# A change to a kernel

A Trainium2 kernel in Tile. Each change is traced through the code before it is run; then its result is given, and at the end why.

## The inputs

The reference program's inputs, by name, type and shape:

~~~text
L0_attn_x: float32 [2, 1024, 512]
L0_attn_wq: float32 [512, 512]
L0_attn_bq: float32 [512]
L0_attn_wk: float32 [512, 512]
L0_attn_bk: float32 [512]
L0_attn_wv: float32 [512, 512]
L0_attn_bv: float32 [512]
L0_attn_wo: float32 [512, 512]
L0_attn_bo: float32 [512]
L0_ffn_W_router: float32 [512, 8]
L0_ffn_W_gate: float32 [512, 1376]
L0_ffn_W_up: float32 [512, 1376]
L0_ffn_W_down: float32 [1376, 512]
L0_ffn_sA_gate: float32 [512, 8]
L0_ffn_sB_gate: float32 [8, 1376]
L0_ffn_sA_up: float32 [512, 8]
L0_ffn_sB_up: float32 [8, 1376]
L0_ffn_sA_down: float32 [1376, 8]
L0_ffn_sB_down: float32 [8, 512]
L0_ffn_A_gate: float32 [8, 512, 8]
L0_ffn_B_gate: float32 [8, 8, 1376]
L0_ffn_A_up: float32 [8, 512, 8]
L0_ffn_B_up: float32 [8, 8, 1376]
L0_ffn_A_down: float32 [8, 1376, 8]
L0_ffn_B_down: float32 [8, 8, 512]
L0_ffn_expert_bias: float32 [8]
~~~

## The kernel

This version passes the check below. Parts that the changes do not touch are left out, as marked.

~~~python
from contextlib import ExitStack
from itertools import cycle
import concourse.bass as bass
import concourse.tile as tile
from concourse import mybir
from concourse.bass import ts
from concourse.masks import make_identity
from concourse._compat import with_exitstack
F32 = mybir.dt.float32
AF = mybir.ActivationFunctionType
ALU = mybir.AluOpType
AX = mybir.AxisListType
P = 128
# ... lines 14 to 41 left out
):
    nc = tc.nc
    PSUM = bass.MemoryType.PSUM
# ... lines 45 to 47 left out
    NT, D = x.shape
    DFF = w_gate.shape[1]
    E = w_router.shape[1]
    LR = a_gate.shape[1]
    RANK = LR // (E + 1)
    ER = E * RANK
    SCALE = 1.0 / RANK
    DK = D // N_HEADS
    HPC = P // DK
    NC = D // P
    NTILE = NT // P
    TB = 512
    TPB = TB // P
    NBATCH = 2
    TPBATCH = NTILE // NBATCH
    BT = NT // NBATCH
    FULL = DFF // P
    NP = FULL // 2
    REST = DFF - FULL * P
    RC = slice(FULL * P, DFF)
    SG = P // 32
    HD = D // 2
    UT = TB // 2
# ... lines 71 to 76 stand in the diff
        return stack.enter_context(tc.tile_pool(name=name, bufs=bufs, reuse_waits="tile", **k))
    const = pool(ctx, "const")
    dram = ctx.enter_context(tc.tile_pool(name="dram", bufs=1, space=DRAM))
    slots = pool(ctx, "slots")
    def slot(k, shape, name):
        return slots.tile([P, *shape], F32, tag=f"s{k}", name=name)
    h_dram = [[dram.tile([2, P, 4, UT], F32, name=f"h_dram{b}_{j}") for j in range(NP)] for b in range(NBATCH)]
    r_dram = [dram.tile([2, REST, 2, UT], F32, name=f"r_dram{b}") for b in range(NBATCH)]
    q_dram = [[dram.tile([2, P, 4, UT], F32, name=f"q_dram{b}_{j}") for j in range(NPQ)] for b in range(NBATCH)]
    kvo_dram = [dram.tile([P, NC, D], F32, name=f"kvo_dram{b}") for b in range(NBATCH)]
    ffn_stack = ExitStack()
    ffn = pool(ffn_stack, "ffn")
    xnT = [[slot(2 * b + i, [2, BT], f"xnT{b}_{i}") for i in range(2)] for b in range(NBATCH)]
    def xt(b, c, cols):
        return xnT[b][c // 2][:, c % 2, cols]
    p2_stack = ExitStack()
    p2 = pool(p2_stack, "p2")
    p2w = pool(p2_stack, "p2w", bufs=2)
    p1_stack = ExitStack()
    p1 = pool(p1_stack, "p1", side="right")
    p1w = pool(p1_stack, "p1w", bufs=2, side="right")
    ident = const.tile([P, P], F32, name="ident")
# ... lines 99 to 107 stand in the diff
    nc.scalar.dma_start(out=wk_sb[:, :, D:], in_=by_chunk(w_router))
    bk_sb = p1.tile([P, D], F32, name="bk_sb")
    nc.scalar.dma_start(out=bk_sb, in_=bk.partition_broadcast(P))
    for c in range(NC):
        nc.sync.dma_start(out=wk_sb[:, c, 0:D], in_=wkT[ts(c, P), :])
# ... lines 113 to 123 stand in the diff
    with nc.allow_non_contiguous_dma("one column for each chunk"):
        nc.sync.dma_start(out=bv_sb, in_=bv.rearrange("(c p) -> p c", p=P))
    bq_sb = p2.tile([P, NC], F32, name="bq_sb")
    nc.sync.dma_start(out=bq_sb, in_=bq)
    n_sa = 2 * NC + FULL + 1
    n_sat = (n_sa + SG - 1) // SG
    sat = const.tile([P, n_sat, P], F32, name="sat")
    sa = p1.tile([P, n_sat * SG, 32], F32, name="sa")
    ones = p1.tile([P, P], F32, name="ones")
    nc.gpsimd.memset(ones, 1.0)
    ksd = []
    for b in range(NBATCH):
        t = p2.tile([P, 2, NC, 32], F32, name=f"ksd{b}")
        nc.gpsimd.memset(t, 0.0)
        ksd.append(t)
    nc.gpsimd.memset(sa, 0.0)
    agu_sb = p2.tile([P, NC, 2 * ER], F32, name="agu_sb")
    def gather_factors():
        for i in range(2):
            nc.gpsimd.tensor_copy(sa[:, i * NC : (i + 1) * NC, 0:RANK], a_in[:, :, i, ER:LR])
            nc.gpsimd.tensor_copy(agu_sb[:, :, i * ER : (i + 1) * ER], a_in[:, :, i, 0:ER])
        nc.gpsimd.tensor_copy(sa[:, 2 * NC : 2 * NC + FULL, 0:RANK], ad_sb[:, 0:FULL, ER:LR])
        nc.gpsimd.tensor_copy(sa[0:REST, 2 * NC + FULL, 0:RANK], ad_sb[0:REST, FULL, ER:LR])
    before = p2.tile([P, E, E], F32, name="before")
    nc.gpsimd.memset(before, 0.0)
    for e in range(1, E):
        nc.gpsimd.memset(before[:, e, 0:e], 1.0)
    spread = p2.tile([P, 2, P], F32, name="spread")
    def make_spread():
        for c in range(SG):
            rows = slice(c * 32, (c + 1) * 32)
            for g in range(2):
                nc.gpsimd.tensor_copy(
                    spread[rows, g, :].rearrange("p (h k) -> p h k", k=DK),
                    ident[rows, :]
# ... lines 159 to 175 stand in the diff
        for i in range(first, first + n):
            st = p1w.tile([P, nc.vector.BN_STATS_DIM], F32, tag="st", name=f"st{i}")
# ... lines 178 to 259 stand in the diff
                nc.vector.tensor_copy(
# ... lines 261 to 266 stand in the diff
            )
        def values(self):
            self.kvd = p1.tile([P, NC, P], F32, tag="kvd", name=f"kvd{self.b}")
            nc.gpsimd.memset(self.kvd, 0.0)
            pv = self.bank(f"pv{self.b}", [P, NC, P])
            for c in range(NC):
                for m in range(NC):
                    nc.tensor.matmul(
                        pv[:, c, :], wv_sb[:, m, ts(c, P)], self.gt[:, m, ts(c, P)], start=(m == 0), stop=(m == NC - 1)
                    )
            for h in range(HPC):
                rows = slice(h * DK, (h + 1) * DK)
                nc.vector.tensor_add(self.kvd[rows, :, rows], self.ksr[rows, :, rows], pv[rows, :, rows])
        def outputs(self, chunks):
            for c in chunks:
                po = self.bank(f"pko{self.b}_{c}")
                nc.tensor.matmul(po, self.kvd[:, c, :], wo_sb[:, c, :], start=True, stop=True)
                nc.scalar.copy(self.gt[:, c, :], po)
            if chunks[-1] == NC - 1:
                nc.sync.dma_start(out=kvo_dram[self.b], in_=self.gt)
    def shared_factors(i):
        pa = bank(f"psa{i}")
# ... lines 289 to 292 left out
    def route(n):
        sc = p2.tile([P, TPB, E], F32, tag="sc", name=f"sc{n}")
        nc.scalar.activation(sc, lg[n], AF.Sigmoid)
        bi = p2.tile([P, TPB, E], F32, tag="bi", name=f"bi{n}")
        nc.vector.tensor_add(bi, sc, eb_sb.unsqueeze(1).to_broadcast([P, TPB, E]))
        sh = [P, TPB, E, E]
        bj = bi.unsqueeze(2).to_broadcast(sh)
        be = bi.unsqueeze(3).to_broadcast(sh)
        gt = p2.tile(sh, F32, tag="gt", name=f"gt{n}")
        nc.vector.tensor_tensor(gt, bj, be, ALU.is_gt)
        eq = p2.tile(sh, F32, tag="eq", name=f"eq{n}")
        nc.vector.tensor_tensor(eq, bj, be, ALU.is_equal)
        nc.vector.tensor_mul(eq, eq, before.unsqueeze(1).to_broadcast(sh))
        nc.vector.tensor_add(gt, gt, eq)
        rank = p2.tile([P, TPB, E], F32, tag="rank", name=f"rank{n}")
        nc.vector.tensor_reduce(rank, gt, AX.X, ALU.add)
        ws = p2.tile([P, TPB, E], F32, name=f"ws{n}")
        nc.vector.scalar_tensor_tensor(ws, rank, TOP_K - 0.5, sc, ALU.is_lt, ALU.mult)
        sm = p2.tile([P, TPB], F32, tag="sm", name=f"sm{n}")
        nc.vector.tensor_reduce(sm, ws, AX.X, ALU.add)
        nc.vector.tensor_scalar_add(sm, sm, DIV_EPS)
        nc.vector.reciprocal(sm, sm)
        nc.vector.tensor_scalar_mul(sm, sm, SCALE)
        nc.vector.tensor_mul(ws, ws, sm.unsqueeze(2).to_broadcast([P, TPB, E]))
        return ws
    def spread_weights(n):
        wx = p2.tile([P, TPB, 2, ER], F32, tag="wx", name=f"wx{n}", bufs=2)
        for t in range(TPB):
            nc.gpsimd.tensor_copy(
                wx[:, t, :, :].rearrange("p i (e r) -> p i e r", r=RANK),
                ws[n][:, t, :].unsqueeze(1).unsqueeze(3).to_broadcast([P, 2, E, RANK]),
            )
        return wx
    def weights_across(n, wx):
        pw = bank(f"pw{n}")
        for t in range(TPB):
            nc.tensor.transpose(pw[:, ts(t, P)], wx[:, t, :, :].rearrange("p i r -> p (i r)"), ident)
# ... lines 330 to 352 stand in the diff
        t = slot(8, [4, 2, HD], "wq_sums")
        a = wq_sb.rearrange("p (k2 k) (m2 m) -> p k2 k m2 m", k=2, m=HD)
        a11, a12, a21, a22 = (a[:, k2, :, m2, :] for m2 in range(2) for k2 in range(2))
        wqs.extend((None, a11, a12, t[:, 3], a22, t[:, 0], t[:, 1], t[:, 2]))
        nc.vector.tensor_add(t[:, 0], a21, a22)
        yield
        nc.vector.tensor_sub(t[:, 1], t[:, 0], a11)
        yield
        nc.vector.tensor_sub(t[:, 2], a11, a21)
# ... lines 362 to 439 stand in the diff
        for c in range(NPQ):
            if b == 0:
                for k in (c, c + NPQ):
                    for g in range(2):
                        q[k, g] = p2w.tile([P, TB], F32, tag=f"qt{k}{g}", name=f"qt{k}{g}", bufs=1)
            else:
                t = slot(4 + c, [4, TB], f"qt1_{c}")
                for i, k in enumerate((c, c + NPQ)):
                    for g in range(2):
                        q[k, g] = t[:, 2 * i + g, :]
        qt.update({(b, k, g): v for (k, g), v in q.items()})
        two = range(NPQ)
        def product(p, banks, start=True):
            for c in two:
                for k in range(2):
                    nc.tensor.matmul(
                        banks[c], wqs[p][:, k, ts(c, P)], tsum[b][p][:, k, :], start=(start and k == 0),
                        stop=(k == 1), skip_group_check=True,
                    )
        def elu(k, g, src=None):
            v = q[k, g]
            src = v if src is None else src
            eq = p2w.tile([P, TB], F32, tag="tmp", name=f"eq{b}_{k}_{g}", bufs=3)
            nc.vector.tensor_scalar(eq, src, bq_sb[:, k : k + 1], 0.0, ALU.add, ALU.min)
            nc.scalar.activation(v, src, AF.Relu, bias=bq_sb[:, k : k + 1])
            nc.scalar.activation(eq, eq, AF.Exp)
            later(lambda: nc.vector.tensor_add(v, v, eq))
        def hook(name):
            for f in hooks.get(name, ()):
                f()
        def pair(name):
            return [bank(f"{name}{b}_{c}") for c in two]
        p2 = pair("pqx")
        product(2, p2)
        hook("P2")
        up = pair("pqu")
        product(1, up)
        for c in two:
# ... lines 478 to 496 stand in the diff
        for c in two:
            nc.vector.tensor_add(u4[c], u4[c], low[c])
        for c in two:
            elu(c + NPQ, 1)
        hook("P7")
        product(3, up, start=False)
        flush()
        for c in two:
            elu(c, 1, up[c])
        hook("P3")
        product(4, low, start=False)
        flush()
        for c in two:
            nc.vector.tensor_add(u2[c], u2[c], low[c])
        for c in two:
            elu(c + NPQ, 0)
        flush()
        hook("P4")
    pending = []
    def later(f):
        pending.append(f)
    def flush():
        while pending:
            pending.pop(0)()
    def low_rank_in(n):
        b, g = divmod(n, 2)
        cols = ts(g, TB)
# ... lines 524 to 528 left out
    def denominators(b):
# ... lines 530 to 535 left out
        den = ffn.tile([P, TB], F32, tag="den", name=f"den{b}")
# ... lines 537 to 556 left out
    def load_weights(j):
        ws = []
# ... lines 559 to 574 left out
        for i, w in enumerate((b_gate, b_up)):
            for k in range(SG):
                nc.sync.dma_start(
                    out=sb[k * 32 : k * 32 + RANK, i, :, :],
                    in_=w[ER:LR, 0 : 2 * NP * P].rearrange("r (h n) -> r h n", h=2)[:, :, ts(j, P)],
                )
        wsum[j] = (ws, sb)
    def fold_pe(j, i, tags=()):
        sb = wsum[j][1]
        pf = []
        for k in range(NC):
            rows = slice(k * 32, k * 32 + RANK)
            name = f"pf{i}_{j}_{k}"
            pf.append(spare_bank(tags[k], name) if tags else bank(name))
            nc.tensor.matmul(pf[k][:, 0 : 2 * P], sat[rows, i, :], sb[rows, i, :, :], start=True, stop=True)
        return pf
    def fold_adds(j, i, pf):
        t = wsum[j][0][i]
        v = t.rearrange("p s (k m) -> p s k m", m=P)
        for k in range(NC):
            at = v[:, k // 2 : k // 2 + 7 : 6, k % 2, :]
            nc.vector.tensor_add(at, at, pf[k][:, 0 : 2 * P].rearrange("p (h m) -> p h m", h=2))
    def fold_sums(j, i):
        t = wsum[j][0][i]
        nc.vector.tensor_add(t[:, S1, :], t[:, A21, :], t[:, A22, :])
        nc.vector.tensor_sub(t[:, S3, :], t[:, A11, :], t[:, A21, :])
# ... lines 601 to 618 stand in the diff
        shared_factors(i)
    p1_stack.close()
    tsp = pool(ctx, "tsp", side="right")
    load_weights(0)
    wx = [spread_weights(n) for n in range(2)]
    for n in range(2):
# ... lines 625 to 635 stand in the diff
            fold_sums(j, i)
        return f
    RA = P // 2
    RB = REST - RA
    def rest_cols(i):
        return slice(i * RA, (i + 1) * RA), slice(P + i * RB, P + (i + 1) * RB)
    def rest_weights():
        both = slot(7, [8, 2 * P], "w_rest").rearrange("p s n -> p (s n)")
        wide = P + 2 * RB
        t = both[:, 0 : NC * wide].rearrange("p (c n) -> p c n", n=wide)
        sb = both[:, NC * wide : (NC + 1) * wide].rearrange("p (i n) -> p i n", i=2)
        bd = both[0 : 2 * ER, (NC + 1) * wide : (NC + 2) * wide]
        nc.gpsimd.memset(bd, 0.0)
        for i, (w, bw) in enumerate(((w_gate, b_gate), (w_up, b_up))):
            rows = slice(i * ER, (i + 1) * ER)
            for at, f in zip(rest_cols(i), (slice(FULL * P, FULL * P + RA), slice(FULL * P + RA, DFF))):
                nc.sync.dma_start(out=t[:, :, at], in_=by_chunk(w)[:, :, f])
                nc.gpsimd.tensor_copy(bd[rows, at], bgu_sb[rows, f])
            for k in range(SG):
                nc.sync.dma_start(out=sb[k * 32 : k * 32 + RANK, i, :], in_=bw[ER:LR, RC])
        return t, sb, bd
    def fold_rest(i):
        t, sb, _ = w_rest
# ... lines 659 to 666 left out
    def rest(b, between=(None, None)):
        t, _, bd = w_rest
        spare = [f"qt{k}{g}" for k in range(NC) for g in range(2)]
        blk = [ts(g, TB) for g in range(2)]
        def gated_rows(ps, first, n, g, dst):
            h, v = (
                p2w.tile([P, TB], F32, tag=spare.pop(0), name=f"{n_}{b}_{g}_{dst.start}", bufs=1) for n_ in ("hr", "ur")
# ... lines 674 to 684 left out
        ps = bank(f"pr{b}_2")
# ... lines 686 to 696 left out
        for g in range(2):
            ps = bank(f"pr{b}_{g}")
# ... lines 699 to 723 left out
    TH = TB // 2
    def sums_of_four(eng, src, to):
        b11, b12 = src[:, :, 0, 0:TH], src[:, :, 0, TH:TB]
        b21, b22 = src[:, :, 1, 0:TH], src[:, :, 1, TH:TB]
# ... lines 728 to 741 left out
    def token_sums_1(eng, b):
        t = xnT[b][0][:, :, TB:BT].rearrange("p k (h n) -> p k h n", n=TH)
        b11, b21 = tsum[b][1][:, 0], tsum[b][1][:, 1]
# ... lines 745 to 750 left out
    def inner_weight_sums(eng, j, ps):
        w = [t.rearrange("p s (k m) -> p s k m", m=P) for t in wsum[j][0]]
        if ps == (3,):
            slots_ = slice(5, 6)
            to = [w[k // 2][:, A21 : A21 + 1, k % 2] for k in range(4)]
        else:
            one = ps == (2,)
            slots_ = slice(1, 2) if one else slice(0, 6, 2)
            wi = p3.tile([P, 1, 4, P], F32, tag="wi2", name=f"wi2_{j}") if one else slot(5, [4, 4, P], f"wi{j}")
            to = [wi[:, 0 : len(ps), k] for k in range(4)]
        g, u = (t[:, slots_] for t in w)
        for f in (
            lambda: eng.tensor_add(to[0], u[:, :, 0], u[:, :, 1]),
            lambda: eng.tensor_sub(to[1], to[0], g[:, :, 0]),
            lambda: eng.tensor_sub(to[2], g[:, :, 0], u[:, :, 0]),
            lambda: eng.tensor_sub(to[3], g[:, :, 1], to[1]),
        ):
            f()
            yield
        for i, p in enumerate(ps):
            WI[j, p] = {1: g[:, i, 0], 2: g[:, i, 1], 3: to[3][:, i], 4: u[:, i, 1],
                        5: to[0][:, i], 6: to[1][:, i], 7: to[2][:, i]}
    def held(name, k):
        return ps_pool[0].tile([P, TB], F32, tag=f"held{k}", name=name)
    def spare_bank(tag, name):
        return ps_pool[0].tile([P, TB], F32, tag=tag, name=name)
    class Inner:
# ... lines 778 to 783 left out
        def a(self):
            self.r = [u_tile(f"r{m}_{self.name}") for m in range(2)]
            ab, x_ = (
                ps_pool[0].tile([P, 2, TH], F32, tag=f"{t}{self.n % 2}", name=f"{t}{self.name}") for t in ("ab", "x")
# ... lines 788 to 814 left out
    def unit(j, b, hooks={}):
        ws = wsum[j][0]
# ... lines 817 to 825 left out
        def product(p, m, k, start=False):
            nc.tensor.matmul(
                pb[m], ws[m][:, A_OF[p], ts(k, P)], tsum[b][p][:, k, :], start=start, stop=True, skip_group_check=True
            )
# ... lines 830 to 841 left out
        def add(eng, to, t, v, ms=(0, 1)):
            for m in ms:
                eng.tensor_add(to[m], t[m], v[m])
        def at(name):
            for f in hooks.get(name, ()):
                f()
# ... lines 848 to 928 left out
        py = [held(f"y{m}_{tag}", m) for m in range(2)]
# ... lines 930 to 962 left out
    def fold_down(js, at, rest=False):
# ... lines 964 to 975 left out
        def sums():
            for (f, v), p in zip(to, pf):
                nc.vector.tensor_add(v, v, p[0 : v.shape[0], :])
            for j in js:
                block_diffs(wd[j])
            if rest:
                for t, w in ((wdr_diff, wdr), (bd_diff, bd_sb)):
                    nc.gpsimd.tensor_sub(t, w[:, 0:HD], w[:, HD:D])
        return products, sums
    def load_kvo(b):
        ws = []
        for j in range(NPQ):
# ... lines 988 to 996 left out
            ws.append(t)
        return ws
    def load_last():
        sb = tsp.tile([P, D], F32, name="sb_d")
        for k in range(SG):
            nc.sync.dma_start(out=sb[k * 32 : k * 32 + RANK, :], in_=b_down[ER:LR, :])
        wdr = tsp.tile([REST + 1, D], F32, name="wdr")
        nc.sync.dma_start(out=wdr[0:REST, :], in_=w_down[RC, :])
        nc.sync.dma_start(out=wdr[REST : REST + 1, :], in_=b_down[LR : LR + 1, :])
        bd = tsp.tile([2 * ER, D], F32, name="bd_sb")
        for i in range(2):
            nc.sync.dma_start(out=bd[i * ER : (i + 1) * ER, :], in_=b_down[0:ER, :])
        diffs = [tsp.tile([w.shape[0], HD], F32, name=n) for w, n in ((wdr, "wdr_diff"), (bd, "bd_diff"))]
        return sb, wdr, bd, *diffs
    sb_d, wdr, bd_sb, wdr_diff, bd_diff = load_last()
    low_rank_in(2)
    low_rank_in(3)
    denominators(1)
# ... lines 1015 to 1020 stand in the diff
    ps8.close()
    p2_stack.close()
# ... lines 1023 to 1045 stand in the diff
    def load_feature(u, i):
        at = RING[(NF * u + i) % len(RING)]
        t = (slots if at[0] == "s" else tsp).tile([P, 8, UT], F32, tag=at, name=f"f{u}_{i}")
        b, s = divmod(u, 2)
        nc.sync.dma_start(out=t[:, 0:4, :], in_=h_dram[b][i][s] if i < NP else q_dram[b][i - NP][s])
        feats[u, i] = t
# ... lines 1052 to 1058 left out
    def next_pair(j):
        pf = {}
        def pe(i):
            return lambda: pf.update({i: fold_pe(j, i, FREE[i])})
        def adds(i):
            return lambda: fold_adds(j, i, pf.pop(i))
        def sums(eng, *ps):
            return lambda: list(inner_weight_sums(eng, j, ps))
        last = {}
        def last_sums(n):
            def f():
                g = last.setdefault(0, inner_weight_sums(nc.vector, j, (1, 5, 6)))
                for _ in range(n):
                    next(g, None)
            return f
        return (
            {"6c": [pe(0)], "1d": [adds(0)], "6d": [pe(1)], "7": [adds(1)]},
            {"6c": [lambda: fold_sums(j, 0)], "2c": [lambda: fold_sums(j, 1), sums(nc.gpsimd, 3)],
             "3b": [sums(nc.gpsimd, 2), last_sums(2)], "3d": [last_sums(3)]},
        )
    for j in range(NP - 1):
# ... lines 1080 to 1087 stand in the diff
    load_down(3, "t3")
    folds = [
        fold_down((1, 3), FREE[0]), fold_down((), ("x1",), rest=True), fold_down((0, 2), FREE[0]),
        fold_down((4,), ("x0", "x1")),
    ]
    unit(NP - 1, 0, {"6c": [folds[0][0]], "1d": [folds[0][1]], "6d": [folds[1][0]], "7": [folds[1][1]]})
# ... lines 1094 to 1098 left out
    unit(NP - 1, 1, {
        "6c": [folds[2][0]], "1d": [folds[2][1]],
        "3b": [lambda: feature_sums(0, 0)], "3c": [folds[3][0]], "3d": [folds[3][1]],
        "w": [lambda: feature_sums(0, 1)], "end": [lambda: feature_sums(0, 2), flush],
# ... lines 1103 to 1105 left out
    tags = cycle(("ab0", "ab1", "x0", "x1"))
# ... lines 1107 to 1123 left out
    def load_unit(u):
# ... lines 1125 to 1129 left out
        for g in range(2):
            t = p4w.tile([P, NQ, D], F32, tag=f"xr{g}", name=f"xr{u}_{g}")
            first = b * BT + g * TB + s * UT
# ... lines 1133 to 1135 left out
    def emit_unit(u, loaded, last):
        hr, xr = loaded
        b, s = divmod(u, 2)
        ps = {
# ... lines 1140 to 1180 left out
        def tmp(name):
# ... lines 1182 to 1193 left out
        for pp in ((2, 7), (3, 4)):
            for p in pp:
                g, w, _ = left[p]
                for q in range(NQ):
                    term(p, q, hr[:, g, ts(q, P)], w)
            for q in range(NQ):
                for p in pp:
                    g, _, w = left[p]
                    rows = slice(g * ER, (g + 1) * ER)
                    term(p, q, had[rows, ts(q, P)], w[rows, :], stop=True)
        for t, d, p in ((x1, d1, 2), (x2, d2, 7), (x2, d1, 7), (x1, d2, 3), (x2, d1, 4)):
# ... lines 1205 to 1207 left out
            first = first1 if t is x1 else first2
# ... lines 1209 to 1220 left out
def _laid_out(inputs):
    import numpy as np
    a = {k: np.asarray(v) for k, v in inputs.items()}
    at = {k[len("L0_attn_"):]: v for k, v in a.items() if k.startswith("L0_attn_")}
# ... lines 1225 to 1251 left out
def kernel(**inputs):
# ... lines 1253 to 1255 left out
    shape = np.asarray(inputs["L0_attn_x"]).shape
    nc = bacc.Bacc("TRN2", target_bir_lowering=False, num_devices=1)
    arrays, args = {}, []
    for name, a in _laid_out(inputs).items():
        a = np.ascontiguousarray(a)
        arrays[f"in_{name}_dram"] = a
        args.append(nc.dram_tensor(f"in_{name}_dram", a.shape, mybir.dt.from_np(a.dtype), kind="ExternalInput").ap())
    args.append(nc.dram_tensor("out_0_dram", (shape[0] * shape[1], shape[2]), F32, kind="ExternalOutput").ap())
# ... lines 1264 to 1267 left out
~~~

## The check

Each version is built for the chip and then run in the instruction-level simulator with its race detector on. The run must end, and the outputs must be finite and agree with the reference within bounds. A version can fail by a data race, a semaphore race, a deadlock, NaN or inf, wrong values, a read of memory that it has not written, or a refusal by the build. The simulator fills memory that was never written with NaN and refuses most reads of bytes that still belong to an earlier tile. Tile gives a tile its slot at its first write; tiles of one tag take their slots in the order in which the code first writes them, while other ready work may be reordered; a deadlock over slots is found when the kernel is built.

## Change 1, to the kernel above

~~~diff
--- before.py
+++ after.py
@@ -71,6 +71,7 @@
     NQ = UT // P
     NPQ = NC // 2
     WARM = 18
+    TILES = [b * TPBATCH + g * TPB + t for b in range(NBATCH) for t in range(TPB) for g in range(2)]
     def by_chunk(w):
         return w.rearrange("(c p) n -> p c n", p=P)
     def pool(stack, name, bufs=1, **k):
@@ -99,9 +100,11 @@
     make_identity(nc, ident)
     x_sb = {}
     x_ring = slot(9, [4, D], "x_ring")
-    def load_x(i):
-        x_sb[i] = x_ring[:, i % 4, :]
-        nc.sync.dma_start(out=x_sb[i], in_=x[ts(i, P), :])
+    def hold(v):
+        nc.vector.memset(v, 0.0)
+    def load_x(n):
+        x_sb[n] = x_ring[:, n % 4, :]
+        nc.sync.dma_start(out=x_sb[n], in_=x[ts(TILES[n], P), :])
     wk_sb = p1.tile([P, NC, D + E], F32, name="wk_sb")
     load_x(0)
     load_x(1)
@@ -113,11 +116,14 @@
         if c % 2:
             load_x(2 + c // 2)
     a_in = p1.tile([P, NC, 2, LR], F32, name="a_in")
-    for i, a in enumerate((a_gate, a_up)):
-        nc.sync.dma_start(out=a_in[:, :, i, :], in_=by_chunk(a))
     ad_sb = const.tile([P, FULL + 1, LR], F32, name="ad_sb")
-    nc.sync.dma_start(out=ad_sb[:, 0:FULL, :], in_=by_chunk(a_down[0 : FULL * P, :]))
-    nc.sync.dma_start(out=ad_sb[0:REST, FULL, :], in_=a_down[RC, :])
+    def load_factors():
+        hold(a_in[:, 0, 0, 0:1])
+        for i, a in enumerate((a_gate, a_up)):
+            nc.sync.dma_start(out=a_in[:, :, i, :], in_=by_chunk(a))
+        hold(ad_sb[:, 0, 0:1])
+        nc.sync.dma_start(out=ad_sb[:, 0:FULL, :], in_=by_chunk(a_down[0 : FULL * P, :]))
+        nc.sync.dma_start(out=ad_sb[0:REST, FULL, :], in_=a_down[RC, :])
     eb_sb = p2.tile([P, E], F32, name="eb_sb")
     nc.sync.dma_start(out=eb_sb, in_=ebias.partition_broadcast(P))
     bv_sb = p1.tile([P, NC], F32, name="bv_sb")
@@ -159,17 +165,19 @@
                     .rearrange("p (c h j) -> p c h j", h=HPC, j=32 // HPC)[:, c, :, 4 * g : 4 * g + 1]
                     .to_broadcast([32, HPC, DK]),
                 )
+    idle = p1.tile([P, 1], F32, name="idle")
+    nc.gpsimd.memset(idle, 0.0)
     mv = p1.tile([P, NTILE, nc.vector.BN_AGGR_DIM], F32, name="mv")
     rstd = p1.tile([P, NTILE], F32, name="rstd")
     wT = [const.tile([P, BT], F32, name=f"wT{b}") for b in range(NBATCH)]
     psum1 = ExitStack()
     ps_kv_pool = pool(psum1, "ps_kv", space=PSUM)
-    ps_pool = [pool(psum1, "ps1", bufs=4, space=PSUM)]
+    ps_pool = [pool(psum1, "ps1", space=PSUM)]
     tags = None
-    def bank(name, shape=None):
-        tag = next(tags) if tags else "ps"
+    def bank(name, shape=None, tag=None):
+        tag = tag or (next(tags) if tags else "ps")
         return ps_pool[0].tile(shape or [P, TB], F32, tag=tag, name=name)
-    warm = bank("warm", [P, NC, P])
+    warm = bank("warm", [P, NC, P], "pt")
     for _ in range(WARM):
         nc.tensor.transpose(warm[:, 0, :], ident, ident)
     def moments(first, n):
@@ -178,82 +186,224 @@
             nc.vector.bn_stats(out=st, in_=x_sb[i])
             nc.vector.bn_aggr(out=mv[:, i, :], in_=st)
     def deviations(first, n):
+        variances(first, n)
+        reciprocals()
+    made = []
+    def variances(first, n):
         sl = slice(first, first + n)
         ve = p1w.tile([P, TPB], F32, tag="ve", name=f"ve{first}")[:, 0:n]
         nc.vector.tensor_scalar_add(ve, mv[:, sl, 1], LN_EPS)
         sd = p1w.tile([P, TPB], F32, tag="sd", name=f"sd{first}")[:, 0:n]
         nc.scalar.activation(sd, ve, AF.Sqrt)
+        if first > 2:
+            nc.scalar.activation(idle, idle, AF.Exp)
+        made.append((first, n, sl, ve, sd))
+    def reciprocals():
+        first, n, sl, ve, sd = made.pop(0)
         r0 = p1w.tile([P, TPB], F32, tag="r0", name=f"r0{first}")[:, 0:n]
         nc.vector.reciprocal(r0, sd)
         nt = p1w.tile([P, TPB], F32, tag="nt", name=f"nt{first}")[:, 0:n]
-        nc.vector.tensor_mul(nt, r0, r0)
-        nc.vector.tensor_mul(nt, nt, ve)
+        cols = [slice(k, k + 1) for k in range(n)]
+        for c in cols:
+            nc.vector.tensor_scalar(nt[:, c], r0[:, c], r0[:, c], ve[:, c], ALU.mult, ALU.mult)
         nc.vector.tensor_scalar(nt, nt, -0.5, 1.5, ALU.mult, ALU.add)
-        nc.vector.tensor_mul(rstd[:, sl], r0, nt)
+        for k, c in enumerate(cols):
+            nc.vector.tensor_scalar_mul(rstd[:, first + k : first + k + 1], nt[:, c], r0[:, c])
     xns = {}
-    def norm(i):
-        xns[i] = p1w.tile([P, D], F32, tag="xn", name=f"xn{i}", bufs=4)
+    def norm(n):
+        k = n % 6
+        xns[n] = (
+            p1w.tile([P, D], F32, tag=f"xn{k}", name=f"xn{n}", bufs=1)
+            if k < 4 else p2w.tile([P, D], F32, tag=f"qt{k - 2}1", name=f"xn{n}", bufs=1)
+        )
         nc.vector.tensor_scalar(
-            xns[i], x_sb[i], mv[:, i, 0:1], rstd[:, i : i + 1], ALU.subtract, ALU.mult
+            xns[n], x_sb[n], mv[:, n, 0:1], rstd[:, n : n + 1], ALU.subtract, ALU.mult
         )
-    def transpose_x(i):
-        pt = bank(f"pt{i}", [P, NC, P])
+    def transpose_x(n, tag="pt"):
+        i = TILES[n]
+        pt = bank(f"pt{i}", [P, NC, P], tag)
         for c in range(NC):
-            nc.tensor.transpose(pt[:, c, :], xns[i][:, ts(c, P)], ident)
+            nc.tensor.transpose(pt[:, c, :], xns[n][:, ts(c, P)], ident)
         for k in range(2):
             nc.scalar.copy(xnT[i // TPBATCH][k][:, :, ts(i % TPBATCH, P)], pt[:, 2 * k : 2 * k + 2, :])
+    KH = HD + E
+    wks = ffn.tile([P, 8 * KH], F32, tag="xa", name="wk_sums").rearrange("p (s k n) -> p s k n", s=4, k=2)
+    wk_of = {
+        (m, k): wk_sb[:, 2 * k : 2 * k + 2, HD:] if m == 0 else wk_sb[:, 2 * k : 2 * k + 2, 0:HD]
+        for m in range(2) for k in range(2)
+    }
+    WK = {1: wk_of[0, 0], 2: wk_of[0, 1], 3: wks[:, 3], 4: wk_of[1, 1],
+          5: wks[:, 0], 6: wks[:, 1, :, 0:HD], 7: wks[:, 2, :, 0:HD]}
+    def key_weight_sums():
+        a11, a12 = (wk_of[0, k][:, :, 0:HD] for k in range(2))
+        a21, a22 = wk_of[1, 0], wk_of[1, 1]
+        s1, s2, s3, s4 = (wks[:, k, :, 0:HD] for k in range(4))
+        nc.gpsimd.tensor_add(s1, a21, a22)
+        nc.gpsimd.tensor_sub(s2, s1, a11)
+        nc.gpsimd.tensor_sub(s3, a11, a21)
+        nc.gpsimd.tensor_sub(s4, a12, s2)
+        for k in range(2):
+            nc.gpsimd.tensor_copy(wks[:, 3 * k, :, HD:], wk_of[0, k][:, :, HD:])
     lg = {}
-    def project_k(i, between=None):
-        cols = ts(i % TPBATCH, P)
-        pk = [bank(f"pk{i}_{s}", [P, HD + s * E]) for s in range(2)]
-        for c in range(NC):
-            if c == NC - 1 and between:
-                between()
-            for s in range(2):
-                nc.tensor.matmul(
-                    pk[s], xt(i // TPBATCH, c, cols), wk_sb[:, c, s * HD : (s + 1) * HD + s * E],
-                    start=(c == 0), stop=(c == NC - 1),
-                )
-        g, t = i // TPB, i % TPB
-        if t == 0:
-            lg[g] = p2.tile([P, TPB, E], F32, tag="lg", name=f"lg{g}", bufs=2)
-        nc.scalar.copy(lg[g][:, t, :], pk[1][:, HD:])
-        kt = p1w.tile([P, D], F32, tag="kt", name=f"kt{i}", bufs=3)
-        for s in range(2):
-            nc.vector.tensor_add(kt[:, ts(s, HD)], pk[s][:, 0:HD], bk_sb[:, ts(s, HD)])
-        ek = p1w.tile([P, D], F32, tag="ek", name=f"ek{i}")
+    for g in range(NTILE // TPB):
+        lg[g] = p2.tile([P, TPB, E], F32, name=f"lg{g}")
+    def elu_min(kt, name):
+        ek = p2w.tile([P, D], F32, tag="tmp", name=name, bufs=3)
         nc.vector.tensor_scalar_min(ek, kt, 0.0)
         nc.scalar.activation(ek, ek, AF.Exp)
-        return kt, ek
+        return ek
     def elu_k(kt, ek):
         nc.vector.scalar_tensor_tensor(kt, kt, 0.0, ek, ALU.max, ALU.add)
-    def accumulate(i, pg, ksum, xn, kt):
-        j = i % TPBATCH
-        if j == 0:
-            nc.gpsimd.tensor_copy(ksum, kt)
+    def k_tile(n):
+        return p1w.tile([P, D], F32, tag="kt", name=f"kt{n}", bufs=4)
+    LO, HI = slice(0, HD), slice(HD, D)
+    def project_k(n, groups, between=None):
+        i = TILES[n]
+        cols = ts(i % TPBATCH, P)
+        kt = k_tile(n)
+        for group in groups:
+            pk = {s: bank(f"pk{n}_{s}", tag=tag)[:, 0 : HD + s * E] for s, tag in group}
+            for c in range(NC):
+                if c == NC - 1 and between:
+                    between()
+                    between = None
+                for s in pk:
+                    nc.tensor.matmul(
+                        pk[s], xt(i // TPBATCH, c, cols), wk_sb[:, c, s * HD : (s + 1) * HD + s * E],
+                        start=(c == 0), stop=(c == NC - 1),
+                    )
+            for s in pk:
+                if s == 1:
+                    nc.scalar.copy(lg[i // TPB][:, i % TPB, :], pk[s][:, HD:])
+                nc.vector.tensor_add(kt[:, ts(s, HD)], pk[s][:, 0:HD], bk_sb[:, ts(s, HD)])
+        return kt
+    TK = {}
+    def pair_token_sums(m):
+        list(pair_token_steps(m))
+    def pair_token_steps(m):
+        b, t = divmod(m, TPB)
+        ca, cb = ts(t, P), slice(TB + t * P, TB + (t + 1) * P)
+        if b == 0:
+            t12, t34 = sums0[0][:, :, :, ca], sums0[1][:, :, :, ca]
         else:
-            nc.gpsimd.tensor_add(ksum, ksum, kt)
-        for m in range(NC):
-            nc.tensor.matmul(pg[m], xn[:, ts(m, P)], kt, start=(j == 0), stop=(j == TPBATCH - 1))
+            t12, t34 = (
+                p2w.tile([P, 2, 2, P], F32, tag=f"qt{t % 2}{g}", name=f"t{'1234'[2 * g : 2 * g + 2]}_{m}", bufs=1)
+                for g in range(2)
+            )
+        b11, b12 = xnT[b][0][:, :, ca], xnT[b][0][:, :, cb]
+        b21, b22 = xnT[b][1][:, :, ca], xnT[b][1][:, :, cb]
+        nc.vector.tensor_sub(t34[:, 0], b22, b12)
+        yield
+        nc.vector.tensor_sub(t12[:, 0], b12, b11)
+        nc.vector.tensor_sub(t12[:, 1], b22, t12[:, 0])
+        nc.vector.tensor_sub(t34[:, 1], b21, t12[:, 1])
+        TK[m] = {1: b11, 2: b21, 3: b22, 4: t34[:, 1], 5: t12[:, 0], 6: t12[:, 1], 7: t34[:, 0]}
+    def accumulate(n, pg, ksum, kt, ms=range(4)):
+        j = n % TPBATCH
+        for m in ms:
+            nc.tensor.matmul(pg[m], xns[n][:, ts(m, P)], kt, start=(j == 0), stop=(j == TPBATCH - 1))
+    def add_keys(late):
+        (na, _, ksum, ka), (_, _, _, kb) = late
+        if na % TPBATCH == 0:
+            nc.gpsimd.tensor_add(ksum, ka, kb)
+        else:
+            for kt in (kb, ka):
+                nc.gpsimd.tensor_add(ksum, ksum, kt)
+    def k_pair(m, late, hooks={}):
+        b, t = divmod(m, TPB)
+        na, nb = 2 * m, 2 * m + 1
+        tk = TK[m]
+        ua, x_, lo = (bank(f"k{n}{m}", tag=n)[:, 0:w] for n, w in (("ua", KH), ("x", KH), ("lo", HD)))
+        ka, kb = k_tile(na), k_tile(nb)
+        la, lb = lg[2 * b][:, t, :], lg[2 * b + 1][:, t, :]
+        l_a, l_b = late
+        ahead = 2 * m + 2 < NTILE
+        def at(name):
+            for f in hooks.get((m, name), ()):
+                f()
+        def product(p, out, start=False):
+            w = WK[p]
+            for k in range(2):
+                nc.tensor.matmul(
+                    out[:, 0 : w.shape[-1]], tk[p][:, k, :], w[:, k, :], start=(start and k == 0), stop=(k == 1),
+                    skip_group_check=True,
+                )
+        product(2, x_, True)
+        product(7, lo, True)
+        product(1, ua, True)
+        def norms():
+            if ahead:
+                for n in range(2 * m + 2, 2 * m + 4):
+                    norm(n)
+                    load_x_if(n + 4)
+        if m == 1:
+            moments(4, 2)
+            variances(4, 2)
+        nc.vector.tensor_copy(la, ua[:, HD:])
+        nc.vector.tensor_add(ka[:, HI], ua[:, 0:HD], bk_sb[:, HI])
+        nc.vector.tensor_add(ka[:, HI], ka[:, HI], x_[:, 0:HD])
+        nc.vector.tensor_add(la, la, x_[:, HD:])
+        if m == 1:
+            reciprocals()
+        norms()
+        at("n")
+        add_keys(late)
+        if m > 1:
+            accumulate(*l_a)
+        else:
+            accumulate(*l_b, ms=range(3))
+        product(6, ua)
+        nc.vector.tensor_add(ka[:, LO], ua[:, 0:HD], bk_sb[:, LO])
+        at("a")
+        if ahead:
+            transpose_x(2 * m + 2)
+        accumulate(*l_b, ms=range(2) if m > 1 else ())
+        more = 2 * m + 4 < NTILE
+        if more:
+            moments(2 * m + 4, 2)
+            variances(2 * m + 4, 2)
+        product(5, ua)
+        nc.vector.tensor_add(kb[:, LO], ua[:, 0:HD], bk_sb[:, LO])
+        nc.vector.tensor_add(kb[:, LO], kb[:, LO], lo)
+        if ahead:
+            transpose_x(2 * m + 3)
+        accumulate(*l_b, ms=range(2, 4) if m > 1 else (3,))
+        at("b")
+        if m > 1 and ahead:
+            pair_token_sums(m + 1)
+        product(4, lo)
+        product(3, ua)
+        nc.vector.tensor_add(ka[:, LO], ka[:, LO], lo)
+        sums = pair_token_steps(2) if m == 1 else iter(())
+        next(sums, None)
+        ea = elu_min(ka, f"ek{na}") if m > 1 else None
+        nc.vector.tensor_add(kb[:, HI], ua[:, 0:HD], bk_sb[:, HI])
+        nc.vector.tensor_copy(lb, ua[:, HD:])
+        ea = ea or elu_min(ka, f"ek{na}")
+        list(sums)
+        elu_k(ka, ea)
+        eb = elu_min(kb, f"ek{nb}")
+        if more:
+            reciprocals()
+        elu_k(kb, eb)
+        return ka, kb
     class Finish:
         def __init__(self, b, pg, ksum):
             self.b, self.pg, self.ksum = b, pg, ksum
             self.made = 0
         def bank(self, name, shape=None):
             if self.b == 0:
-                return bank(name, shape)
+                return bank(name, shape, "pt" if name in ("pr0", "pko0_3") else "x")
             self.made += 1
             return ps_kv_pool.tile(shape or [P, TB], F32, tag=f"pg{(self.made - 1) % NC}", name=name)
         def copies(self):
             self.gt = slot(7, [NC, D], f"gt{self.b}")
             for m in range(NC):
                 nc.scalar.copy(self.gt[:, m, :], self.pg[m])
-        def sums(self):
+        def chunk_sums(self):
             pc = self.bank(f"pc{self.b}", [P, NC])
             for c in range(NC):
                 nc.tensor.matmul(pc[:, c : c + 1], self.ksum[:, ts(c, P)], ones[:, 0:1], start=True, stop=True)
-            pr = self.bank(f"pr{self.b}")
-            nc.tensor.matmul(pr, ones, self.ksum, start=True, stop=True)
             k = ksd[self.b]
             for h in range(HPC):
                 rows = slice(h * DK, (h + 1) * DK)
@@ -261,6 +411,9 @@
                     k[rows, 0, :, 8 * h : 8 * h + 4], pc[rows, :].unsqueeze(2).to_broadcast([DK, NC, 4])
                 )
             nc.gpsimd.tensor_copy(k[:, 1, :, 4:32], k[:, 0, :, 0:28])
+        def sums(self):
+            pr = self.bank(f"pr{self.b}")
+            nc.tensor.matmul(pr, ones, self.ksum, start=True, stop=True)
             self.ksr = p1.tile([P, NC, P], F32, tag="ksr", name=f"ksr{self.b}")
             nc.vector.tensor_mul(
                 self.ksr, bv_sb.unsqueeze(2).to_broadcast([P, NC, P]), pr.rearrange("p (c n) -> p c n", n=P)
@@ -330,23 +483,28 @@
         nc.scalar.copy(wT[n // 2][:, ts(n % 2, TB)], pw)
     tsum = []
     tsum_pair = []
+    def take_sums(b, i):
+        if not i:
+            t = slot(10 if b == 0 else 9, [2, 2, TB], f"t12_{b}")
+            tsum.append({1: xnT[b][0][:, :, 0:TB], 2: xnT[b][1][:, :, 0:TB], 3: xnT[b][1][:, :, TB:BT]})
+            tsum_pair.append(t)
+            tsum[b].update({5: t[:, 0], 6: t[:, 1]})
+        else:
+            t = slot(11, [2, 2, TB], "t34_0") if b == 0 else tsp.tile([P, 2, 2, TB], F32, tag="t2", name="t34_1")
+            tsum[b].update({7: t[:, 0], 4: t[:, 1]})
+        return t
     def token_sums(b):
         b11, b12 = xnT[b][0][:, :, 0:TB], xnT[b][0][:, :, TB:BT]
         b21, b22 = xnT[b][1][:, :, 0:TB], xnT[b][1][:, :, TB:BT]
-        ts_ = {1: b11, 2: b21, 3: b22}
-        tsum.append(ts_)
-        t12 = slot(10 if b == 0 else 9, [2, 2, TB], f"t12_{b}")
-        tsum_pair.append(t12)
-        ts_[5], ts_[6] = t12[:, 0], t12[:, 1]
-        nc.vector.tensor_sub(ts_[5], b12, b11)
+        t12, t34 = take_sums(b, 0), None
+        nc.vector.tensor_sub(t12[:, 0], b12, b11)
         yield
-        nc.vector.tensor_sub(ts_[6], b22, ts_[5])
+        nc.vector.tensor_sub(t12[:, 1], b22, t12[:, 0])
         yield
-        t34 = slot(11, [2, 2, TB], "t34_0") if b == 0 else tsp.tile([P, 2, 2, TB], F32, tag="t2", name="t34_1")
-        ts_[7], ts_[4] = t34[:, 0], t34[:, 1]
-        nc.vector.tensor_sub(ts_[7], b22, b12)
+        t34 = take_sums(b, 1)
+        nc.vector.tensor_sub(t34[:, 0], b22, b12)
         yield
-        nc.vector.tensor_sub(ts_[4], b21, ts_[6])
+        nc.vector.tensor_sub(t34[:, 1], b21, t12[:, 1])
         yield
     wqs = []
     def query_weight_sums():
@@ -362,78 +520,84 @@
         yield
         nc.vector.tensor_sub(t[:, 3], a12, t[:, 1])
         yield
-    for i in range(2):
-        moments(i, 1)
-        deviations(i, 1)
-        norm(i)
-        load_x(i + 4)
+    def statistics(n):
+        if n < NTILE:
+            moments(n, 2)
+            deviations(n, 2)
+    def load_x_if(n):
+        if n < NTILE:
+            load_x(n)
+    for n in range(2):
+        moments(n, 1)
+        deviations(n, 1)
+        norm(n)
+        load_x(n + 4)
     transpose_x(0)
-    wq_sums, sums0, sums1 = query_weight_sums(), token_sums(0), token_sums(1)
-    late = None
+    wq_sums, sums1 = query_weight_sums(), token_sums(1)
+    sums0 = [take_sums(0, i) for i in range(2)]
     fin = []
     ws = {}
-    for i in range(NTILE):
-        if i == 0:
-            wv_sb = slot(4, [NC, D], "wv_sb")
-            nc.sync.dma_start(out=wv_sb, in_=by_chunk(wvT))
-        if i == 1:
-            wo_sb = slot(5, [NC, D], "wo_sb")
-            nc.sync.dma_start(out=wo_sb, in_=by_chunk(woT))
-        if i == 2:
-            wq_sb = slot(6, [NC, D], "wq_sb")
-            nc.sync.dma_start(out=wq_sb, in_=by_chunk(wqT))
-        if 0 < i < NTILE - 1:
-            transpose_x(i + 1)
-        if i == 0:
+    def routed(n):
+        ws[n] = route(n)
+    hooks = {
+        (1, "b"): [lambda: load_weights(wq_sb, wqT)],
+        (2, "n"): [lambda: next(wq_sums), load_factors],
+        (2, "b"): [lambda: next(wq_sums), lambda: load_weights(wv_sb, wvT)],
+        (3, "n"): [lambda: next(wq_sums), lambda: next(wq_sums)],
+        (3, "b"): [lambda: load_weights(wo_sb, woT), lambda: pair_token_sums(0), gather_factors, make_spread],
+        (4, "b"): [lambda: fin.append(Finish(0, pg, ksum)), lambda: fin[0].copies()],
+        (5, "a"): [lambda: fin[0].sums(), lambda: fin[0].chunk_sums()],
+        (6, "a"): [lambda: fin[0].values()],
+        (6, "b"): [lambda: fin[0].outputs((0,))],
+        (7, "a"): [lambda: routed(0), lambda: fin[0].outputs((1,))],
+        (7, "b"): [lambda: fin[0].outputs((2, 3))],
+    }
+    def load_weights(t, w):
+        hold(t[:, 0, 0:1])
+        nc.sync.dma_start(out=t, in_=by_chunk(w))
+    late = None
+    for m in range(NTILE // 2):
+        if m == 0:
             moments(2, 1)
-            deviations(2, 1)
-        if i + 2 < NTILE:
-            norm(i + 2)
-        if i + 6 < NTILE:
-            load_x(i + 6)
-        kt, ek = project_k(i, (lambda: transpose_x(1)) if i == 0 else None)
-        if i == 0:
+            variances(2, 1)
+            reciprocals()
+            norm(2)
+            load_x(6)
             moments(3, 1)
-        more = i % 2 == 1 and i + 3 < NTILE
-        if more:
-            moments(i + 3, 2)
-        elu_k(kt, ek)
-        if more:
-            deviations(i + 3, 2)
-        if i == 0:
-            deviations(3, 1)
-        n = i // TPB - 1
-        if i % TPB == 0 and n >= 0:
-            ws[n] = route(n)
-        if i == 1:
-            gather_factors()
-            make_spread()
-        t = i - TPBATCH
-        if t == 3:
-            fin[0].outputs((0, 1))
-        if t == 4:
-            fin[0].outputs((2, 3))
-        if late is not None:
-            accumulate(*late)
-            if t == 0:
-                fin.append(Finish(0, late[1], late[2]))
-                fin[0].copies()
-            if t == 1:
-                fin[0].sums()
-            if t == 2:
-                fin[0].values()
-        if i % TPBATCH == 0:
-            pg = [ps_kv_pool.tile([P, D], F32, tag=f"pg{m}", name=f"pg{i}_{m}") for m in range(NC)]
-            ksum = p1.tile([P, D], F32, tag="ksum", name=f"ksum{i}")
-        late = (i, pg, ksum, xns.pop(i), kt)
-        if i in (5, 6, 7, 9):
-            next(wq_sums)
-        if i in (10, 11, 13, 14):
-            next(sums0)
+            ka = project_k(0, [[(0, "lo"), (1, "ua")]], lambda: transpose_x(1))
+            variances(3, 1)
+            key_weight_sums()
+            ea = elu_min(ka, "ek0")
+            reciprocals()
+            norm(3)
+            load_x(7)
+            kb = project_k(1, [[(1, "x"), (0, "pt")]])
+            transpose_x(2, "lo")
+            elu_k(ka, ea)
+            eb = elu_min(kb, "ek1")
+            transpose_x(3, "ua")
+            pair_token_sums(1)
+            elu_k(kb, eb)
+        else:
+            if m == 1:
+                wq_sb = slot(6, [NC, D], "wq_sb")
+            if m == 2:
+                wv_sb = slot(4, [NC, D], "wv_sb")
+            if m == 3:
+                wo_sb = slot(5, [NC, D], "wo_sb")
+            ka, kb = k_pair(m, late, hooks)
+        if m % TPB == 0:
+            pg = [ps_kv_pool.tile([P, D], F32, tag=f"pg{k}", name=f"pg{m}_{k}") for k in range(NC)]
+            ksum = p1.tile([P, D], F32, tag="ksum", name=f"ksum{m}")
+        late = (2 * m, pg, ksum, ka), (2 * m + 1, pg, ksum, kb)
+        if m == 0:
+            accumulate(*late[0])
+    tags = cycle(("x", "pt", "ua", "lo"))
     bgu_sb = ffn.tile([2 * ER, DFF], F32, name="bgu_sb")
     for i, w in enumerate((b_gate, b_up)):
         nc.sync.dma_start(out=bgu_sb[i * ER : (i + 1) * ER, :], in_=w[0:ER, :])
-    xa = [ffn.tile([P, BT], F32, name=f"xa{b}") for b in range(NBATCH)]
+    both = ffn.tile([P, 8 * KH], F32, tag="xa", name="xa")
+    xa = [both[:, b * BT : (b + 1) * BT] for b in range(NBATCH)]
     qt = {}
     def query_unit(b, hooks):
         q = {}
@@ -478,19 +642,19 @@
             nc.scalar.copy(q[c, 0], up[c])
         for c in two:
             nc.vector.tensor_add(q[c, 0], q[c, 0], p2[c])
-        for c in two:
-            elu(c, 0)
         hook("P1")
         product(6, up, start=False)
         u2 = [q[c + NPQ, 0] for c in two]
         for c in two:
             nc.scalar.copy(u2[c], up[c])
-        flush()
+        for c in two:
+            elu(c, 0)
         hook("P6")
         product(5, up, start=False)
         u4 = [q[c + NPQ, 1] for c in two]
         for c in two:
             nc.scalar.copy(u4[c], up[c])
+        flush()
         hook("P5")
         low = pair("pqv")
         product(7, low)
@@ -601,18 +765,22 @@
         nc.vector.tensor_sub(t[:, S2, :], t[:, S1, :], t[:, A11, :])
         nc.vector.tensor_sub(t[:, S4, :], t[:, A12, :], t[:, S2, :])
     def last_sums():
-        ws[3] = route(3)
-        accumulate(*late)
-        fin.append(Finish(1, late[1], late[2]))
+        add_keys(late)
+        for args in late:
+            accumulate(*args)
+        for n in (1, 2):
+            routed(n)
+        fin.append(Finish(1, pg, ksum))
         fin[1].copies()
     query_unit(0, {
         "P2": [last_sums],
-        "P6": [lambda: fin[1].sums()],
+        "P6": [lambda: fin[1].chunk_sums(), lambda: fin[1].sums(), lambda: routed(3)],
         "P5": [lambda: fin[1].values()],
         "P7": [lambda: next(sums1), lambda: next(sums1)],
         "P3": [lambda: fin[1].outputs((0, 1, 2, 3))],
     })
     psum1.close()
+    tags = None
     ps8 = ExitStack()
     ps_pool[0] = pool(ps8, "ps", bufs=8, space=PSUM)
     for i in range(n_sat):
@@ -625,11 +793,16 @@
         weights_across(n, wx[n])
     low_rank_in(0)
     low_rank_in(1)
+    xdiff = []
+    def token_diffs(b, tag):
+        xdiff.append(ffn.tile([P, TB], F32, tag=tag, name=f"xdiff{b}"))
+        nc.gpsimd.tensor_sub(xdiff[b], xa[b][:, 0:TB], xa[b][:, TB:BT])
     denominators(0)
     for _ in range(2):
         next(sums1)
     for n in range(2, 4):
         weights_across(n, spread_weights(n))
+    token_diffs(0, "xd")
     def fold(j, i):
         def f():
             fold_adds(j, i, fold_pe(j, i))
@@ -1015,6 +1188,7 @@
     list(token_sums_56(nc.vector, 0, slot(6, [2, 4, TH], "ti56_0")))
     rest(0, (fold(0, 0), lambda: attend(1, 0)))
     attend(1, 1)
+    token_diffs(1, "den")
     token_sums_1(nc.vector, 0)
     rest(1, (fold(0, 1), lambda: list(inner_weight_sums(nc.vector, 0, (1, 5, 6)))))
     flush()
@@ -1023,23 +1197,17 @@
     ps_pool[0] = pool(ctx, "ps", space=PSUM)
     for k in (2, 3, 0, 1):
         held(f"place{k}", k)
+    list(inner_weight_sums(nc.gpsimd, 0, (3,)))
     ph3 = ExitStack()
     up_ = pool(ph3, "u", bufs=10)
     hp = pool(ph3, "hp", bufs=3)
     p3 = pool(ph3, "p3")
     ti56_1 = p3.tile([P, 2, 4, TH], F32, name="ti56_1")
-    for p in (2, 3):
-        list(inner_weight_sums(nc.gpsimd, 0, (p,)))
+    list(inner_weight_sums(nc.gpsimd, 0, (2,)))
     list(token_sums_23(0, slot(4, [2, 4, TH], "ti23_0")))
     token_sums_1(nc.gpsimd, 1)
     list(token_sums_56(nc.gpsimd, 1, ti56_1))
     list(token_sums_23(1, slot(7, [2, 4, TH], "ti23_1")))
-    xdiff = []
-    for b in range(NBATCH):
-        xdiff.append(ffn.tile([P, TB], F32, tag="den" if b == 0 else "xd", name=f"xdiff{b}"))
-    def token_diffs():
-        for b in range(NBATCH):
-            nc.gpsimd.tensor_sub(xdiff[b], xa[b][:, 0:TB], xa[b][:, TB:BT])
     RING = ("s10", "s11", "s4", "s7", "s5", "s9", "t2", "s2", "s3")
     NF = NP + NPQ
     feats = {}
@@ -1080,8 +1248,6 @@
         if j > 0:
             load_weights(j + 1)
         first, second = next_pair(j + 1)
-        if j == 0:
-            first["2c"] = [token_diffs]
         unit(j, 0, first)
         unit(j, 1, second)
     load_down(1, 8)
~~~

### Trace

1. Hunks in order.
- TILES: a list of tile numbers. `load_x` indexes by n and reads `x[ts(TILES[n], P)]`. `hold` is a one-column vector memset.
- Factor loads move into `load_factors`.
- A new p1 tile `idle` is memset once. The ps1 pool goes to bufs=1 with tags pt, lo, ua, x.
- `deviations` splits into `variances` and `reciprocals`, with an added Exp on `idle`. `norm` cycles six buffers. `wks` takes ffn tag "xa". `k_pair` is a seven-product scheme.
- `Finish.bank` takes tag x or pt; `chunk_sums` is split from `sums`.
- `take_sums`, the hooks and the pair loop are new. `xa` becomes one tile. The elu calls move in `query_unit`.
- The body of `last_sums` changes, and `token_diffs` and `inner_weight_sums` are re-placed.

2. TILES. The value is b*8 + g*4 + t, so n=0,1,2,3 give 0,4,1,5; n=8 gives 8; n=15 gives 15. Pair m has b=m//4, t=m%4, and columns t*128 and 512+t*128. `transpose_x` writes columns `ts(i % TPBATCH, P)`: for n=3, i=5, column 640 = 512+128. `pair_token_steps` uses `slice(TB + t * P, ...)`, also 640. `lg[2 * b + 1][:, t, :]` matches i//4=1, i%4=1. `mv` and `rstd` are indexed by n in writer and reader alike, so the order is consistent.

3. Is x_ring overwritten before use? Loads 0 to 3 come first, then 4 and 5 after norms 0 and 1, and 6 and 7 after norms 2 and 3. Pair 1 takes moments 4,5, then norms 4,5, then loads 8,9; later `moments(6, 2)` reads loads 6,7. Pair 6 norms 14,15, whose moments were taken in pair 5 (`2 * m + 4 < NTILE`). Each load follows the last reader of its slice.

4. Normalised tiles: slot n%6. In pair m the live tiles are 2m-2 to 2m+1, and norms write 2m+2 and 2m+3, replacing 2m-4 and 2m-3, which were accumulated in pair m-1. Six slots are enough. Tags qt21 and qt31 are not used by the batch-1 token sums, which take qt00, qt01, qt10, qt11.

5. The products. A11 and A12 are the HI columns, A21 and A22 the LO columns. S1=A21+A22, S2=S1-A11, S3=A11-A21, S4=A12-S2; T1=b12-b11, T2=b22-T1, T3=b22-b12, T4=b21-T2.
- ka HI = P1+P2, which is right.
- ka LO = P1+P6+P7+P4, right with this sign of T4.
- kb LO = P1+P6+P5+P7, right.
- kb HI = P1+P6+P5+P3, right.
Router columns: r0·b11, then P5 adds r0·(b12-b11), P6 is only HD wide, and P3 adds r1·b22. That is the second token's logit. `tensor_copy(wks[:, 3 * k, :, HD:], ...)` fills those columns of slots 0 and 3 before products 5 and 3 read them.

6. PSUM bits. Each of x_, lo and ua has its own 2 KiB bank, and only its first matmul has start. The Trainium skill's PSUM page says a start matmul clears the bits of one bank over the quadrants written, so ua and lo do not disturb each other. The later products add where P1 or P7 set the bits. The widest tile, HD+E, stays inside `[P, TB]`.

7. PSUM slots. Four pg banks plus pt, lo, ua, x make eight. Does a hook take x while x_ is live? The last x_ read is `nc.vector.tensor_add(la, la, x_[:, HD:])`, before every at(...). In pair 5, pr0 takes pt before `transpose_x(2 * m + 2)`; in pair 7 `ahead` is false. Nothing waits in a circle.

8. ksum has one slot. In pair 5 `add_keys(late)` first writes the second ksum, while `fin[0].sums()` at (5,"a") still reads the first. The write needs the old tile's release, hence the pr0 and pc0 matmuls. Those need the old ksum (finished in pair 4's add_keys), `ones`, and banks pt and x, and nothing from the new ksum. The waiting is one-directional, so no cycle is visible.

9. pg. Finish(0) is made at (4,"b"), after the last `accumulate(*l_b, ...)`, with the old pg still bound, and the copies come at once. The new pg is first written in pair 5. Row n=0 is accumulated at m==0, n=1 in pair 1 as range(3) then (3,), and 14 and 15 in `last_sums`. Every n appears once per m.

10. Names. `load_weights(t, w)` is bound before the loop, and the later `def load_weights(j)` rebinds it before `load_weights(0)`. The hook lambdas look up wq_sb, wv_sb and wo_sb late, after assignment in pairs 1, 2, 3. wq_sums has four yields and four nexts. `make_spread` and `gather_factors` run at (3,"b"), after `load_factors` at (2,"n").

11. Space and operands. The "xa" tile is 8*KH floats against 2*BT before, a small growth; kt gains one buffer and ek leaves. The `tensor_scalar` operands `r0[:, c]` and `ve[:, c]` are [P,1], legal for VectorE. GpSimd additions touch SBUF only. Whether another tile uses tag "xd" lies in left-out lines.

12. idle. `nc.gpsimd.memset(idle, 0.0)` runs once. Then `if first > 2: nc.scalar.activation(idle, idle, AF.Exp)` reads and writes the same tile. Does its value stay bounded? Calls to `variances`: first=0 and 1 (via `deviations`), 2, and 3 in m==0; then 4 and 6 in pair 1, 8 in pair 2, 10 in pair 3, 12 in pair 4, 14 in pair 5. Those above 2 are 3, 4, 6, 8, 10, 12, 14, which is seven Exp calls.
- first=3: exp(0) = 1.
- first=4: 2.718.
- first=6: 15.15.
- first=8: about 3.81e6.
- first=10: exp(3.81e6) overflows fp32 (above about 88.7) to +inf.
- first=12 and 14: exp(inf) = inf.
No line resets idle between calls. The dependence from each call to the next fixes this order on every schedule.

13. Does the inf reach an output? No printed line other than that activation reads idle, so the results stay finite. The failure is an inf on the way, in pair 3, written by ScalarE into SBUF.

14. Remaining hunks. The elu order in `query_unit` still flushes before q is used. `token_diffs(0, "xd")` follows `low_rank_in(0)` and `low_rank_in(1)`. `inner_weight_sums(nc.gpsimd, 0, (3,))` touches no p3 tile, so it may precede that pool. The second batch's `token_diffs` under "den" follows `attend(1, 1)`, whose body is unseen.

15. Weighing. Numbering, slots, banks and algebra close. The one certain finding is the repeated Exp of idle, infinite from its fifth call on every schedule. The doubt is whether the check counts an inf that reaches no output. Since NaN or inf is listed as a failure in its own right, the forecast is that the run stops on a non-finite value in pair 3.

Verdict before the run: it produces NaN or inf (chance of passing: 18 in 100).

### Result

The version produced NaN or inf.

~~~text
NonfiniteError: dt.float32@idle_148_set:[[1, 128], [1, 1]]_acted has 128 nonfinite elements, 100%
~~~

## Trying a fix

Step 12 found this fault: the message names `idle`, `[[1, 128], [1, 1]]` is its one column over 128 partitions, and all 128 elements are non-finite because each Exp feeds the next. A repair must give every call the same bounded input; a separate source column does.

~~~diff
--- before.py
+++ after.py
@@ -166,5 +166,5 @@
                     .to_broadcast([32, HPC, DK]),
                 )
-    idle = p1.tile([P, 1], F32, name="idle")
+    idle = p1.tile([P, 2], F32, name="idle")
     nc.gpsimd.memset(idle, 0.0)
     mv = p1.tile([P, NTILE, nc.vector.BN_AGGR_DIM], F32, name="mv")
@@ -197,5 +197,5 @@
         nc.scalar.activation(sd, ve, AF.Sqrt)
         if first > 2:
-            nc.scalar.activation(idle, idle, AF.Exp)
+            nc.scalar.activation(idle[:, 1:2], idle[:, 0:1], AF.Exp)
         made.append((first, n, sl, ve, sd))
     def reciprocals():
~~~

The memset zeroes both columns, the Exp reads only column 0 and writes only column 1, so each of the seven calls gives 1. The Exp stays where the change put it. The tile grows by 4 bytes per partition, within padding. The main risk is a second fault hidden behind the stopped run, in the PSUM slots, ksum or left-out lines, but the trace closed most of those. Chance of passing: 85 in 100.

The patched version passed the check.

The pass confirms that the repeated Exp of `idle` was the one thing this check refused; the patched version was not run on a chip. The patch cures the fault: all seven calls stay in place and read a zero that they do not write. It costs only one more column. Since no printed line uses the value of `idle` as data, the patch removes the inf but is not seen to change anything that reaches an output. The cause's "must give every call the same bounded input" is too strong: inputs that differ would do, if each is small enough for a finite Exp.

## Why change 1 failed

An in-place activation repeated with no reset iterates its function, and an iterated Exp soon leaves fp32; the check stops at an activation's nonfinite result, whether or not an output uses it. Before the change there was no `idle` tile and no Exp in `deviations`, so nothing could grow.

On a chip (not run) no harm is apparent. No printed line uses `idle` as data for anything else, and the Trainium skill's ScalarE page gives Exp a defined result for +Inf. Only the checker objects.

The trace in hindsight. Steps 12 and 13 hold and decide the case: the chain of calls overflows at the fifth, and no other printed line reads `idle`.

The open doubt in step 15, whether an inf that reaches no output counts, is settled: the check stops on it.

The patched version changes only the `idle` lines, so its pass agrees with what steps 2 to 11 conclude about numbering, slots, banks and algebra. Steps 11 and 14 left tag "xd" and the body of `attend` to unseen lines; no fault showed there.

To carry over. When a change repeats an activation, even a dummy one whose result nobody uses, check whether its output is also its input; if so and nothing resets it, count its calls and iterate the function by hand, because this check also rejects an activation's nonfinite result that reaches no output.
